# A change to a kernel

A Trainium2 kernel in Tile for eight cores. Each change is traced through the code before it is run; then its result is given, and at the end why.

## The inputs

From the reference program:

~~~python
kernel_name = 'mk_conv_seq_d1_conv_nhwc512_0f6552'
_drawn_inputs = setup_float32
def setup_float32(seed: int = 0):
    np.random.seed(seed)
    _w = jnp.asarray
    def _rec_inputs():
        import jax
        import jax.numpy as jnp
        _gk = jax.random.key(0)
        x = -0.0001748 + 1 * jax.random.normal(jax.random.fold_in(_gk, 1), (16, 30, 30, 512), jnp.float32)
        return x
    x = _rec_inputs()
    def _L0_conv_setup():
        import jax, jax.numpy as jnp
        import numpy as np
        D_MODEL = 512
        NUM_HEADS = 8
        BIAS_SIZE = 2 * 30 - 1
        LN_EPS = 1e-05
        def _spatial_bias_matrix(spatial_bias, H, W):
            idx = jnp.arange(H * W)
            hh, ww = (idx // W, idx % W)
            dist = jnp.abs(hh[:, None] - hh[None, :]) + jnp.abs(ww[:, None] - ww[None, :])
            return spatial_bias[:, 0][dist]
        key = jax.random.key(0)
        ks = jax.random.split(key, 12)
        d = D_MODEL
        s = 1.0 / np.sqrt(d)
        inp = {'x': jax.random.normal(ks[0], (16, 30, 30, d), dtype=jnp.float32), 'wq': jax.random.normal(ks[1], (d, d), dtype=jnp.float32) * s, 'bq': jnp.zeros((d,), jnp.float32), 'wk': jax.random.normal(ks[2], (d, d), dtype=jnp.float32) * s, 'bk': jnp.zeros((d,), jnp.float32), 'wv': jax.random.normal(ks[3], (d, d), dtype=jnp.float32) * s, 'bv': jnp.zeros((d,), jnp.float32), 'wo': jax.random.normal(ks[4], (d, d), dtype=jnp.float32) * s, 'bo': jnp.zeros((d,), jnp.float32), 'ln_gamma': jnp.ones((d,), jnp.float32), 'ln_beta': jnp.zeros((d,), jnp.float32), 'spatial_bias': jax.random.normal(ks[5], (BIAS_SIZE, BIAS_SIZE), dtype=jnp.float32) * 0.02}
        return inp
    _L0_conv_all = _L0_conv_setup()
    _L0_conv_in = {k: v for k, v in _L0_conv_all.items() if k in ('wq', 'bq', 'wk', 'bk', 'wv', 'bv', 'wo', 'bo', 'ln_gamma', 'ln_beta', 'spatial_bias', )}
    del _L0_conv_all
    return {
        "x": x,
        "L0_conv_wq": _L0_conv_in["wq"],
        "L0_conv_bq": _L0_conv_in["bq"],
        "L0_conv_wk": _L0_conv_in["wk"],
        "L0_conv_bk": _L0_conv_in["bk"],
        "L0_conv_wv": _L0_conv_in["wv"],
        "L0_conv_bv": _L0_conv_in["bv"],
        "L0_conv_wo": _L0_conv_in["wo"],
        "L0_conv_bo": _L0_conv_in["bo"],
        "L0_conv_ln_gamma": _L0_conv_in["ln_gamma"],
        "L0_conv_ln_beta": _L0_conv_in["ln_beta"],
        "L0_conv_spatial_bias": _L0_conv_in["spatial_bias"],
    }
def setup_float32(seed=0):
    import zlib
    import numpy as np
    out = dict(_drawn_inputs(seed))
    spreads = {'L0_conv_bq': (0.0, 0.8),
     'L0_conv_bk': (0.0, 2.0),
     'L0_conv_bv': (0.0, 0.1),
     'L0_conv_bo': (0.0, 0.1),
     'L0_conv_ln_gamma': (1.0, 0.2),
     'L0_conv_ln_beta': (0.0, 0.1)}
    factors = {'L0_conv_spatial_bias': 39.002}
    for name, (base, spread) in spreads.items():
        noise = np.random.default_rng([zlib.crc32(name.encode()), seed]).standard_normal(out[name].shape)
        drawn = base * np.exp(spread * noise) if base else spread * noise
        out[name] = jnp.asarray(drawn.astype(out[name].dtype))
    for name, factor in factors.items():
        out[name] = (out[name] * factor).astype(out[name].dtype)
    return out
def setup_inputs():
    return {k: jnp.asarray(v).astype(jnp.bfloat16) for k, v in setup_float32(0).items()}
~~~

## The kernel

This version passes the check below.

~~~python
import numpy as np
import concourse.bass as bass
import concourse.masks as masks
from concourse import mybir
from concourse.kernels.custom_comms.mesh import tile_mesh_allgather_device
from concourse.libnrt import ArmIdentity, get_dma_mask_from_physical
ACT = mybir.ActivationFunctionType
OP = mybir.AluOpType
BF = mybir.dt.bfloat16
F32 = mybir.dt.float32
EPS = 1e-5
DEN = (1e-12, 1e18)
BMAX = 30.0
NTOK, D, NKT, G = 900, 512, 7, 30
CN = 450
QT = [(0, 128), (128, 128), (256, 128), (384, 66)]
CH = [[(0, 450, QT), (450, 450, QT)],
      [(q, 128, [(0, 128)]) for q in range(0, 768, 128)] + [(q, 66, [(0, 66)]) for q in (768, 834)]]
XT = [[(q0 + t, m) for q0, _, tiles in CH[b] for t, m in tiles] for b in range(2)]
PIECES = [(0, 0, 4), (0, 4, 8)] + [(1, c, c + 1) for c in range(6)] + [(1, 6, 8)]
def kt_groups(n):
    g = 512 // n
    return [list(range(k, min(k + g, NKT))) for k in range(0, NKT, g)]
def piece_rows(b, t0, t1):
    return b * NTOK + XT[b][t0][0], sum(m for _, m in XT[b][t0:t1])
def input_shard_spec():
    return {"x": (("core_a", "core_b", "hbm"), None, None, None)}
def _rank_table():
    arms = [ArmIdentity(k, n=128) for k in range(128)]
    return {a.logical: a for a in arms}
def kernel(tc, ins, outs):
    nc = tc.nc
    x = ins["x"][:].rearrange("b h w d -> (b h w) d")
    out = outs[0][:].rearrange("b h w d -> (b h w) d")
    W = {n: ins[f"L0_conv_w{n}"] for n in "qkvo"}
    B = {n: ins[f"L0_conv_b{n}"] for n in "qkvo"}
    sbias = ins["L0_conv_spatial_bias"]
    by_rank = _rank_table()
    PE, DVE, ACTE, POOL, SP = nc.tensor, nc.vector, nc.scalar, nc.gpsimd, nc.sync
    groups = [list(range(8))]
    import contextlib
    with contextlib.ExitStack() as outer, contextlib.ExitStack() as es:
        keep = outer.enter_context(tc.tile_pool(name="keep", bufs=1))
        flag = keep.tile([1, 1], F32, name="flag")
        flags = keep.tile([1, 8, 1], F32, name="flags")
        cst = es.enter_context(tc.tile_pool(name="cst", bufs=1))
        ppool = es.enter_context(tc.tile_pool(name="pp", bufs=24))
        wk2 = es.enter_context(tc.tile_pool(name="wk2", bufs=2))
        wk3 = es.enter_context(tc.tile_pool(name="wk3", bufs=3))
        wk8 = es.enter_context(tc.tile_pool(name="wk8", bufs=8))
        ps_sc = es.enter_context(tc.tile_pool(name="ps_sc", bufs=2, space=bass.MemoryType.PSUM))
        ps_m = es.enter_context(tc.tile_pool(name="ps_m", bufs=4, space=bass.MemoryType.PSUM))
        dr = es.enter_context(tc.tile_pool(name="dr", bufs=1, space=bass.MemoryType.DRAM))
        land = [dr.tile([8, piece_rows(*p)[1], D], BF, name=f"land{i}", addr_space="Local")
                for i, p in enumerate(PIECES)]
        HT = dr.tile([G, 59 * G], BF, name="HT", addr_space="Local")
        xn = [cst.tile([128, 8, D], BF, name=f"xn{b}") for b in range(2)]
        wt = {n: cst.tile([128, 4, D], BF, name=f"w{n}") for n in "qkvo"}
        z = cst.tile([G, G], BF, name="z")
        ACTE.dma_start(out=z[:], in_=bass.AP(sbias, 0, [[59, G], [59, G]]))
        def load_x(b, eng):
            for i, n in ((0, 3), (3, 1), (4, 3), (7, 1)) if b == 0 else ((0, 6), (6, 1), (7, 1)):
                r0 = b * NTOK + XT[b][i][0]
                m = XT[b][i][1]
                eng.dma_start(out=xn[b][:m, i:i + n, :], in_=x[r0:r0 + n * m, :].rearrange("(t p) d -> p t d", p=m))
        load_x(0, SP)
        def load_w(n, eng, c0=0, c1=D):
            eng.dma_start(out=wt[n][:, :, c0:c1], in_=W[n][:, c0:c1].rearrange("(t p) o -> p t o", p=128))
        load_w("k", ACTE, 0, 128)
        load_w("q", ACTE, 0, 128)
        load_w("k", ACTE, 128)
        load_w("q", ACTE, 128)
        warm = cst.tile([128, 512], BF, name="warm")
        DVE.memset(warm[:], 0.0)
        dummy = cst.tile([128, 1], F32, name="dummy")
        ACTE.activation(dummy[:], warm[:, 0:1], ACT.Exp)
        ident = cst.tile([128, 128], BF, name="ident")
        masks.make_identity(nc, ident[:])
        perm = cst.tile([G, 59], BF, name="perm")
        POOL.memset(perm[:], 0.0)
        for sgn in (1, -1):
            POOL.affine_select(out=perm[:], in_=perm[:], compare_op=OP.not_equal, fill=1.0,
                               base=-29 * sgn, pattern=[[sgn, 59]], channel_multiplier=-1)
        bc = {}
        def bcast(name, src, eng):
            t = cst.tile([128, D], BF, name=name)
            eng.dma_start(out=t[:], in_=bass.AP(src, 0, [[0, 128], [1, D]]))
            bc[name] = t
        mask = cst.tile([32, 8], F32, name="mask")
        POOL.memset(mask[:], 1.0)
        POOL.affine_select(out=mask[:], in_=mask[:], compare_op=OP.is_ge, fill=0.0,
                           base=0, pattern=[[-4, 8]], channel_multiplier=1)
        POOL.affine_select(out=mask[:], in_=mask[:], compare_op=OP.is_ge, fill=0.0,
                           base=3, pattern=[[4, 8]], channel_multiplier=-1)
        neghalf = cst.tile([128, 1], F32, name="neghalf")
        POOL.memset(neghalf[:], -0.5)
        bqk = {}
        for n in "kq":
            raw = cst.tile([128, 4], BF, name=f"b{n}r")
            POOL.dma_start(out=raw[:], in_=B[n][:].rearrange("(t p) -> p t", p=128))
            bqk[n] = raw
        bcast("bv", B["v"], POOL)
        for n in "kq":
            raw = bqk[n]
            bqk[n] = cst.tile([128, 4], F32, name=f"b{n}f")
            POOL.tensor_copy(bqk[n][:], raw[:])
        E = cst.tile([128, NKT, NTOK], BF, name="E")
        EL = cst.tile([32, NTOK], BF, name="EL")
        hta = HT[:]
        def bias_table():
            zp = ps_m.tile([59, G], F32, name="m")
            PE.matmul(zp[:], perm[:], z[:], start=True, stop=True)
            r = cst.tile([59, 59], BF, name="rtab")
            ACTE.activation(r[:, 29:59], zp[:], ACT.Exp)
            DVE.tensor_copy(bass.AP(r[:].tensor, r[:].offset + 28, [list(r[:].ap[0]), [-1, 29]]), r[:, 30:59])
            hm = cst.tile([59, G, G], BF, name="hm")
            DVE.tensor_copy(hm[:], bass.AP(r[:].tensor, r[:].offset + 29, [list(r[:].ap[0]), [-1, G], [1, G]]))
            load_w("v", SP)
            SP.dma_start(out=bass.AP(hta.tensor, hta.offset, [[G, 59], [59 * G, G], [1, G]]), in_=hm[:])
            for t in (0, 4, 1, 5, 2, 6, 3):
                eng = SP if t < 4 else POOL
                k, end = t * 128, t * 128 + 128
                while k < end:
                    kh, kw = divmod(k, G)
                    n = min(G - kw, end - k)
                    eng.dma_start(
                        out=E[k - t * 128:k - t * 128 + n, t, :],
                        in_=bass.AP(hta.tensor, hta.offset + kw * 59 * G + (29 - kh) * G, [[59 * G, n], [1, NTOK]]))
                    k += n
            for h in range(8):
                SP.dma_start(out=EL[4 * h:4 * h + 4, :],
                             in_=bass.AP(hta.tensor, hta.offset + 26 * 59 * G, [[59 * G, 4], [1, NTOK]]))
            load_x(1, SP)
            bcast("bo", B["o"], SP)
            load_w("o", SP)
            bcast("ga", ins["L0_conv_ln_gamma"], SP)
            bcast("be", ins["L0_conv_ln_beta"], SP)
        ones = cst.tile([128, 1], BF, name="ones")
        POOL.memset(ones[:], 1.0)
        xT = [cst.tile([128, 4, NTOK], BF, name=f"xT{b}") for b in range(2)]
        QTt = [[cst.tile([128, NTOK], BF, name=f"Q{b}{j}") for j in range(4)] for b in range(2)]
        KTt = [[cst.tile([128, NTOK], BF, name=f"K{b}{j}") for j in range(4)] for b in range(2)]
        V = [cst.tile([128, NKT, 8, 66], BF, name=f"V{b}") for b in range(2)]
        VL = [cst.tile([128, 8, 66], BF, name=f"VL{b}") for b in range(2)]
        KL = [cst.tile([128, 4, 128], BF, name=f"KL{b}") for b in range(2)]
        PL = [cst.tile([128, NTOK], BF, name=f"PL{b}") for b in range(2)]
        R = cst.tile([128, 40, 8], F32, name="R")
        for b in range(2):
            POOL.memset(KL[b][:], 0.0)
            POOL.memset(VL[b][:], 0.0)
            POOL.memset(V[b][:, :, :, 64:65], 1.0)
            POOL.memset(PL[b][:], 0.0)
        POOL.memset(R[:], 1.0)
        clock, waiting = [0], []
        def later(steps, fn, *a):
            waiting.append((clock[0] + steps, len(waiting), fn, a))
        def step():
            clock[0] += 1
            for w in sorted([w for w in waiting if w[0] <= clock[0]], key=lambda w: w[:2]):
                waiting.remove(w)
                w[2](*w[3])
        def t_x(b, i):
            q0, p = XT[b][i]
            ps = ps_m.tile([128, 4, 128], BF, name="m")
            for d in range(4):
                PE.transpose(ps[:, d, :p], xn[b][:p, i, 128 * d:128 * d + 128], ident[:p, :p])
            o = xT[b][:, :, q0:q0 + p]
            if b == 0 and i % 2:
                later(1, ACTE.copy, o, ps[:, :, :p])
            else:
                later(1, DVE.tensor_copy, o, ps[:, :, :p])
        def add_bo(b, i):
            p = XT[b][i][1]
            POOL.tensor_tensor(xn[b][:p, i, :], xn[b][:p, i, :], bc["bo"][:p, :], OP.add)
        def proj(b, n, j, h):
            dst = (QTt if n == "q" else KTt)[b][j]
            ps = ps_m.tile([128, 512], F32, name="m")
            for d in range(4):
                PE.matmul(ps[:, :CN], wt[n][:, d, 128 * j:128 * j + 128], xT[b][:, d, h * CN:h * CN + CN],
                          start=d == 0, stop=d == 3)
            o = dst[:, h * CN:h * CN + CN]
            if n == "q" or b + j > 0:
                later(1, lambda: ACTE.activation(o, ps[:, :CN], ACT.Identity, bias=bqk[n][:, j:j + 1]))
            else:
                later(1, lambda: DVE.tensor_scalar(o, ps[:, :CN], bqk[n][:, j:j + 1], None, OP.add))
            if n == "k" and h == 1:
                for e in range(2):
                    later(3, POOL.tensor_copy, KL[b][64 * e:64 * e + 64, j, 8 * j + 4 * e:8 * j + 4 * e + 4],
                          dst[64 * e:64 * e + 64, 896:900])
        bvv = bc["bv"][:].rearrange("p (h d) -> p h d", h=8)
        def vproj(b, t):
            ps = ps_m.tile([128, 512], F32, name="m")
            for d in range(4):
                PE.matmul(ps[:], xT[b][:, d, 128 * t:128 * t + 128], wt["v"][:, d, :], start=d == 0, stop=d == 3)
            later(1, DVE.tensor_tensor, V[b][:, t, :, 0:64], ps[:].rearrange("p (h d) -> p h d", h=8), bvv, OP.add)
        xl = {}
        def xrep(b):
            xl[b] = cst.tile([128, 4, 32, 4], BF, name="xl")
            POOL.tensor_copy(xl[b][:], xT[b][:, :, 896:900].unsqueeze(2).to_broadcast([128, 4, 32, 4]))
        def vleft(b):
            ps = ps_m.tile([128, 512], F32, name="m")
            for d in range(4):
                PE.matmul(ps[:], xl[b][:, d, :, :].rearrange("p a b -> p (a b)"), wt["v"][:, d, :], start=d == 0, stop=d == 3)
            tmp = cst.tile([32, 8, 64], F32, name="vltmp")
            def evac():
                DVE.tensor_tensor(tmp[:], ps[0:32, :].rearrange("p (h d) -> p h d", h=8), bvv[0:32], OP.add)
                DVE.tensor_tensor(VL[b][0:32, :, 0:64], tmp[:], mask[:].unsqueeze(2).to_broadcast([32, 8, 64]), OP.mult)
                DVE.tensor_copy(VL[b][0:32, :, 64:65], mask[:].unsqueeze(2))
            later(1, evac)
        def sleft(b, c):
            ps = ps_m.tile([128, 512], F32, name="m")
            for j in range(4):
                PE.matmul(ps[:, :CN], KL[b][:, j, :], QTt[b][j][:, c * CN:c * CN + CN], start=j == 0, stop=j == 3)
            p = PL[b][:, c * CN:c * CN + CN]
            later(1, lambda: ACTE.activation(p[0:32, :], ps[0:32, :CN], ACT.Exp, scale=0.125))
            later(3, DVE.tensor_tensor, p[0:32, :], p[0:32, :], EL[:, c * CN:c * CN + CN], OP.mult)
        P = {}
        def score(u, ks):
            b, c, j = u
            q0, n, _ = CH[b][c]
            nk = len(ks)
            ps = ps_sc.tile([128, 2, 512], F32, name="sc")
            p = ppool.tile([128, 2, 512], BF, name="P")
            for i, k in enumerate(ks):
                P[u, k] = (p, i * n)
                for h in range(2):
                    PE.matmul(ps[:, h, i * n:i * n + n], KTt[b][j][64 * h:64 * h + 64, 128 * k:128 * k + 128],
                              QTt[b][j][64 * h:64 * h + 64, q0:q0 + n], start=True, stop=True)
            ACTE.activation(p[:, :, :nk * n], ps[:, :, :nk * n], ACT.Exp, scale=0.125)
            on_pool = (ks[0] == 4 and j < 3 if c < 6 else c == 6 and j % 2 == 0) if nk > 1 else ks[0] in (2, 5)
            eng = POOL if on_pool else DVE
            if nk == 1:
                return (eng.tensor_tensor, p[:, :, :n], p[:, :, :n],
                        E[:, ks[0], q0:q0 + n].unsqueeze(1).to_broadcast([128, 2, n]), OP.mult)
            pv = p[:, :, :nk * n].rearrange("p h (k q) -> p h k q", k=nk)
            return (eng.tensor_tensor, pv, pv,
                    E[:, ks[0]:ks[0] + nk, q0:q0 + n].unsqueeze(1).to_broadcast([128, 2, nk, n]), OP.mult)
        ctx = {}
        ctxT = {}
        def av(u, half):
            b, c, j = u
            cq0, n, tiles = CH[b][c]
            if half == 0:
                ctx[u] = wk3.tile([128, 4, 128], BF, name="ctx") if len(tiles) > 1 else wk8.tile([128, 1, 128], BF, name="ctxs")
            pst = ps_m.tile([128, 512], F32, name="m")
            ps = pst[:, 0:260].rearrange("p (a h d) -> p a h d", a=2, h=2)
            mine = tiles[2 * half:2 * half + 2]
            for qi, (q0, m) in enumerate(mine):
                PE.matmul(ps[:m, qi, :, :], PL[b][:, cq0 + q0:cq0 + q0 + m], VL[b][:, 2 * j:2 * j + 2, 0:65],
                          start=qi == 0, stop=False, skip_group_check=True)
            for qi, (q0, m) in enumerate(mine):
                for h in range(2):
                    for kt in range(NKT):
                        p, o = P[u, kt]
                        PE.matmul(ps[:m, qi, h, :], p[:, h, o + q0:o + q0 + m], V[b][:, kt, 2 * j + h, 0:65],
                                  start=False, stop=kt == NKT - 1, skip_group_check=True)
            rr = R[:, units.index(u), 4 * half:4 * half + 4].rearrange("p (a h) -> p a h", a=2)
            if len(mine) == 2 and mine[1][1] == 128:
                groups = [(0, 2, 128)]
            else:
                groups = [(a, a + 1, m) for a, (_, m) in enumerate(mine)]
            def evac():
                for a0, a1, m in groups:
                    DVE.reciprocal(rr[:m, a0:a1, :], ps[:m, a0:a1, :, 64])
                    DVE.tensor_tensor(
                        ctx[u][:m, 2 * half + a0:2 * half + a1, :].rearrange("p a (h d) -> p a h d", h=2),
                        ps[:m, a0:a1, :, 0:64],
                        rr[:m, a0:a1, :].unsqueeze(3).to_broadcast([m, a1 - a0, 2, 64]), OP.mult)
            later(1, evac)
        def ctr(u):
            b, c, j = u
            _, n, tiles = CH[b][c]
            if (b, c) not in ctxT:
                ctxT[b, c] = (wk2.tile([128, 4, CN], BF, name="ctxT") if len(tiles) > 1
                                 else wk3.tile([128, 4, 128], BF, name="ctxTs"))
            ps = ps_m.tile([128, 512], BF, name="m")
            for qt, (q0, m) in enumerate(tiles):
                PE.transpose(ps[:, q0:q0 + m], ctx[u][:m, qt, :], ident[:m, :m])
            later(1, DVE.tensor_copy, ctxT[b, c][:, j, :n], ps[:, :n])
        def oproj(b, c, qt):
            cq0, _, tiles = CH[b][c]
            q0, m = tiles[qt]
            i = [t for t, _ in XT[b]].index(cq0 + q0)
            tail = b == 1 and c >= 6
            ps = ps_sc.tile([128, 2, 512], F32, name="sc")[:, 0, :] if tail else ps_m.tile([128, 512], F32, name="m")
            for j in range(4):
                PE.matmul(ps[:m, :], ctxT[b, c][:, j, q0:q0 + m], wt["o"][:, j, :], start=j == 0, stop=j == 3 and not tail)
            st = wk3.tile([128, 6], F32, name="st")
            mv = wk3.tile([128, 2], F32, name="mv")
            rs = wk3.tile([128, 2], F32, name="rs")
            if tail:
                PE.matmul(ps[:m, :], ident[:m, :m], xn[b][:m, i, :], start=False, stop=True)
                rt = ps
            else:
                rt = wk3.tile([128, D], F32, name="rt")
                later(1, DVE.tensor_tensor, rt[:m, :], ps[:m, :], xn[b][:m, i, :], OP.add)
            yt = wk3.tile([128, D], BF, name="yt")
            def stats():
                DVE.bn_stats(st[:m, :], rt[:m, :])
                DVE.bn_aggr(mv[:m, :], st[:m, :])
            on_pool = (b, c) != (0, 0) and not tail
            def rstd():
                POOL.tensor_scalar(rs[:m, 0:1], mv[:m, 1:2], EPS, None, OP.add)
                POOL.tensor_tensor(rs[:m, 0:1], rs[:m, 0:1], neghalf[:m, :], OP.pow)
                if on_pool:
                    POOL.tensor_scalar(yt[:m, :], rt[:m, :], mv[:m, 0:1], rs[:m, 0:1], OP.subtract, OP.mult)
                else:
                    POOL.tensor_scalar(rs[:m, 1:2], mv[:m, 0:1], rs[:m, 0:1], -1.0, OP.mult, OP.mult)
            def norm():
                ACTE.activation(yt[:m, :], rt[:m, :], ACT.Identity, bias=rs[:m, 1:2], scale=rs[:m, 0:1])
            def scale():
                DVE.tensor_tensor(yt[:m, :], yt[:m, :], bc["ga"][:m, :], OP.mult)
                DVE.tensor_tensor(xn[b][:m, i, :], yt[:m, :], bc["be"][:m, :], OP.add)
            if tail:
                stats()
                rstd()
                norm()
                scale()
                return
            later(2, stats)
            later(4, rstd)
            if not on_pool:
                later(7, norm)
            later(9, scale)
        outk = out.rearrange("(k r) d -> k r d", k=8)
        def send(cc, i):
            b, t0, t1 = PIECES[i]
            r0, n = piece_rows(*PIECES[i])
            parts, at = [], 0
            for m in (128, 66):
                ts = [t for t in range(t0, t1) if XT[b][t][1] == m]
                if ts:
                    parts.append((at, m, m * len(ts), xn[b][:m, ts[0]:ts[-1] + 1, :]))
                    at += m * len(ts)
            def rows(ap, p):
                return ap.rearrange("(t p) d -> p t d", p=p)
            for arm in tc.SwitchCoreId([mybir.EngineType.Pool, mybir.EngineType.SP], n=128):
                rank = arm.logical % 8
                base = arm.logical - rank
                if rank == 0:
                    if i == 0:
                        cc.wait_entry_barrier(synchronizes=[l[:] for l in land] + [flags[:]])
                    for p0, p, pn, src in parts:
                        SP.dma_start(out=rows(out[r0 + p0:r0 + p0 + pn, :], p), in_=src)
                    cnt = sum(len(parts) *
                              get_dma_mask_from_physical(by_rank[base + k].pa.phys, arm.pa.phys).bit_count()
                              for k in range(1, 8))
                    cc.wait_inc(cc.sems[i], cnt, acquire=[land[i][:]])
                    SP.dma_start(out=outk[1:8, r0:r0 + n, :], in_=land[i][1:8, :, :])
                else:
                    dst = by_rank[base].pa
                    kw = dict(remote_sem=cc.sems[i], pid=dst.pnc, routing_id=dst.rid,
                              dma_engine_mask=get_dma_mask_from_physical(arm.pa.phys, dst.phys))
                    for p0, p, pn, src in parts:
                        cc.remote_dma(rows(land[i][rank, p0:p0 + pn, :], p), src, **kw)
        okn = cst.tile([128, 3], BF, name="okn")
        POOL.memset(okn[:], 0.0)
        NR1 = 24
        def check(col):
            v, m, lo, hi = ((R[:, :NR1, :].rearrange("p u e -> p (u e)"), 128, 1 / DEN[1], 1 / DEN[0]),
                            (z[:], G, -BMAX, BMAX),
                            (R[:, NR1:, :].rearrange("p u e -> p (u e)"), 128, 1 / DEN[1], 1 / DEN[0]))[col]
            o = cst.tile([m, v.shape[1]], F32, name=f"ok{col}")
            DVE.tensor_scalar(o[:], v, lo, None, OP.is_ge)
            DVE.scalar_tensor_tensor(o[:], v, hi, o[:], OP.is_le, OP.mult)
            with nc.allow_low_precision("a count up to 192"):
                DVE.tensor_reduce(okn[:m, col:col + 1], o[:], mybir.AxisListType.X, OP.add)
        def tell(cc):
            check(2)
            fp = ps_m.tile([1, 512], F32, name="m")
            PE.matmul(fp[:, 0:3], ones[:], okn[:], start=True, stop=True)
            DVE.tensor_reduce(flag[:], fp[:, 0:3], mybir.AxisListType.X, OP.add)
            cc.remote_dma_broadcast_einops(flags[:], flag[:], remote_sem=cc.sems[len(PIECES)], repeat="R p f -> S p R f")
        units = [(b, c, j) for b in range(2) for c in range(len(CH[b])) for j in range(4)]
        kts = [(u, k) for u in units for k in kt_groups(CH[u[0]][u[1]][1])]
        bursts = [kts[i:i + 2] for i in range(0, len(kts), 2)]
        unit_start, unit_end = {}, {}
        for i, bu in enumerate(bursts):
            for u, k in bu:
                unit_start.setdefault(u, i)
                unit_end[u] = i
        with tc.collective(replica_groups=groups, shared_outs=[l[:] for l in land] + [flags[:]], sems=len(PIECES) + 1) as cc:
            with tc.manual_schedule(engines={mybir.EngineType.PE, mybir.EngineType.DVE, mybir.EngineType.Activation,
                                                  mybir.EngineType.Pool, mybir.EngineType.SP}):
                wp = ps_m.tile([128, 512], F32, name="m")
                for i in range(8):
                    PE.matmul(wp[:], warm[:, 0:128], warm[:], start=True, stop=True)
                for i in range(4):
                    t_x(0, i)
                    step()
                step()
                bias_table()
                for i in range(4, 8):
                    t_x(0, i)
                    step()
                for n, h in (("k", 0), ("q", 0), ("k", 1), ("q", 1)):
                    proj(0, n, 0, h)
                    step()
                xrep(0)
                F = []
                def add(name, dl, cost, pre, fn, *a):
                    F.append((dl, len(F), name, cost, pre, fn, a))
                for j in range(1, 4):
                    for n in "kq":
                        for h in range(2):
                            add((n, 0, j, h), unit_start[(0, 0, j)] - 2, 0.95, [], proj, 0, n, j, h)
                for b in range(2):
                    first = 2 if b == 0 else unit_start[(1, 0, 0)] - 2
                    for t in range(NKT):
                        add(("v", b, t), first + t * (1 if b == 0 else 0.7), 1.08, [(("x", b, 7), 2)], vproj, b, t)
                    if b:
                        add(("xl", b), first - 3, 0.0, [(("x", b, 7), 2)], xrep, b)
                    add(("vl", b), first + (6.5 if b == 0 else 4), 1.08, [(("xl", b), 2)], vleft, b)
                for i in range(8):
                    add(("x", 1, i), unit_start[(0, 1, 1)] + i / 4, 0.27, [(("u", (0, 0, 1)), 2)], t_x, 1, i)
                for j in range(4):
                    for n in "kq":
                        for h in range(2):
                            add((n, 1, j, h), unit_start[(1, 0, j)] - 4 + j, 0.95, [(("x", 1, 7), 2)], proj, 1, n, j, h)
                for b in range(2):
                    for c in range(2):
                        for i in range(4):
                            add(("bo", b, 4 * c + i), unit_start[(0, 0, 3) if b == 0 else (0, 1, 2)] + (2 if b == 0 else 1) * (4 * c + i), 0.0,
                                [(("x", b, 7), 2), (("u", (0, 0, 2)), 2)], add_bo, b, 4 * c + i)
                        pre = [((n, b, j, 1), 2) for n in "kq" for j in range(4)]
                        add(("sl", b, c), (unit_end[(0, c, 0)] + (4 if c == 0 else -2)) if b == 0 else unit_start[(1, 0, 3)] + c, 0.95, pre, sleft, b, c)
                nb = len(bursts)
                OPDL = {(0, 0): unit_end[(0, 0, 3)] + 9, (0, 1): unit_end[(0, 1, 3)] + 8}
                for ui, u in enumerate(units):
                    b, c, j = u
                    tiles = CH[b][c][2]
                    big = len(tiles) > 1
                    lag = 2 if big else (4, 4, 4, 3, 3, 3, 2, 2)[c]
                    dl = unit_end[u] + (7 if big else lag + 2)
                    q0, n, _ = CH[b][c]
                    pre = [(("u", u), lag)] + [(("sl", b, h), 3) for h in range(2) if q0 < h * CN + CN and q0 + n > h * CN] + [
                        (("v", b, NKT - 1), 2), (("vl", b), 2)]
                    nh = (len(tiles) + 1) // 2
                    for h in range(nh):
                        add(("av", u, h), dl + 0.1 * h, 1.1 if big else 0.55, pre, av, u, h)
                    add(("ct", u), dl + (1.2 if big else 3 if c < 3 else 1), 0.27 if big else 0.1,
                        [(("av", u, nh - 1), 1 if big or c >= 3 else 2)], ctr, u)
                    if j == 3:
                        for qt in range(len(tiles)):
                            odl = OPDL[b, c] + 2 * qt if big else dl + (5 if c < 3 else 2.1)
                            add(("op", b, c, qt), odl, 1.08, [(("ct", (b, c, jj)), 1 if big or c >= 3 else 2) for jj in range(4)] + (
                                    [(("u", units[-1]), 0)] if b == 1 and c >= 6 else []),
                                oproj, b, c, qt)
                        last = [t for t, _ in XT[b]].index(CH[b][c][0] + tiles[-1][0])
                        for i, (pb, t0, t1) in enumerate(PIECES):
                            if (pb, t1 - 1) == (b, last):
                                add(("send", i), (OPDL[b, c] + 2 * len(tiles) - 1.5) if big else dl + (5.1 if c < 3 else 2.2), 0.0,
                                    [(("op", b, c, len(tiles) - 1), 0)], later, 12 if c < 6 else 0, send, cc, i)
                add(("ok", 1), 20, 0.0, [], check, 1)
                add(("ok", 0), unit_end[(1, 4, 3)], 0.0, [(("av", units[NR1 - 1], 0), 2)], check, 0)
                add(("tell",), nb + 30, 0.0, [(("av", units[-1], 0), 1), (("ok", 0), 0), (("ok", 1), 0)], tell, cc)
                F.sort()
                early = sum(f[3] for f in F if f[0] < 32)
                emitted = {("x", 0, 7): -9, ("xl", 0): -9, ("k", 0, 0, 1): -9, ("q", 0, 0, 1): -9}
                complete = set(emitted)
                done = 0.0
                def ready(f, i):
                    return all(p in complete and (i is None or emitted[p] + lag <= i) for p, lag in f[4])
                def run(f, i):
                    F.remove(f)
                    before = list(waiting)
                    f[5](*f[6])
                    emitted[f[2]] = i
                    new = [w[0] - clock[0] for w in waiting if w not in before]
                    if new:
                        later(max(new), complete.add, f[2])
                    else:
                        complete.add(f[2])
                    if f[3]:
                        step()
                        if mults and mults[0][0] <= i:
                            multiply()
                    return f[3]
                mults = []
                def multiply():
                    _, u, end, m = mults.pop(0)
                    m[0](*m[1:])
                    if end:
                        complete.add(("u", u))
                for i, bu in enumerate(bursts):
                    done0 = done
                    for u, k in bu:
                        mults.append((i + (3 if i < 2 else 2 if i < 5 else 1), u, NKT - 1 in k, score(u, k)))
                        if NKT - 1 in k:
                            emitted["u", u] = i
                    step()
                    while F:
                        due = next((f for f in F if f[0] <= i and ready(f, None)), None)
                        cand = next((f for f in F if ready(f, i)), None)
                        if due is not None:
                            done += run(due, i)
                        elif cand is not None and (done < early * (i + 1) / 32 if i < 30 else done < done0 + 2.2):
                            done += run(cand, i)
                        else:
                            break
                    while mults and mults[0][0] <= i:
                        multiply()
                while mults:
                    multiply()
                while F:
                    f = next((f for f in F if ready(f, None)), None)
                    if f is None:
                        step()
                    else:
                        run(f, nb + 9)
                while waiting:
                    step()
                cc.wait_inc(cc.sems[len(PIECES)], 16, acquire=[flags[:]])
        es.close()
        total = keep.tile([1, 1], F32, name="total")
        DVE.tensor_reduce(total[:], flags[:].rearrange("p r f -> p (r f)"), mybir.AxisListType.X, OP.add)
        totali = keep.tile([1, 1], mybir.dt.int32, name="totali")
        DVE.tensor_scalar(totali[:], total[:], -1.0, 8.0 * (128 * 40 * 8 + G * G), OP.mult, OP.add)
        unsafe = nc.values_load(totali[:], skip_runtime_bounds_check_because="it is only compared with 0")
        with tc.If(unsafe > 0):
            exact(tc, ins, out, groups)
def exact(tc, ins, out, groups):
    nc = tc.nc
    PE, DVE, ACTE, POOL, SP = nc.tensor, nc.vector, nc.scalar, nc.gpsimd, nc.sync
    x = ins["x"][:].rearrange("b h w d -> (b h w) d")
    T, NT = 100, 9
    with tc.tile_pool(name="xc", bufs=1) as cst, tc.tile_pool(name="xw", bufs=2) as wk, \
            tc.tile_pool(name="xs", bufs=1, space=bass.MemoryType.PSUM) as ps1, \
            tc.tile_pool(name="xp", bufs=2, space=bass.MemoryType.PSUM) as ps2, \
            tc.tile_pool(name="xd", bufs=1, space=bass.MemoryType.DRAM) as dr:
        res = dr.tile([2 * NTOK, D], BF, name="res", addr_space="Local")
        every = dr.tile([8, 2 * NTOK, D], BF, name="every", addr_space="Local")
        HT = dr.tile([G, 59 * G], BF, name="HTx", addr_space="Local")
        BM = dr.tile([NTOK, NTOK], BF, name="BM", addr_space="Local")
        wt = {}
        for n in "qkvo":
            wt[n] = cst.tile([128, 4, D], BF, name=f"xw{n}")
            SP.dma_start(out=wt[n][:], in_=ins[f"L0_conv_w{n}"][:, :].rearrange("(t p) o -> p t o", p=128))
        bqk = {}
        for n in "qk":
            raw = cst.tile([128, 4], BF, name=f"xb{n}r")
            SP.dma_start(out=raw[:], in_=ins[f"L0_conv_b{n}"][:].rearrange("(t p) -> p t", p=128))
            bqk[n] = cst.tile([128, 4], F32, name=f"xb{n}")
            DVE.tensor_copy(bqk[n][:], raw[:])
        bc = {}
        for n in ("bv", "bo", "ln_gamma", "ln_beta"):
            bc[n] = cst.tile([T, D], BF, name=f"x{n}")
            SP.dma_start(out=bc[n][:], in_=bass.AP(ins[f"L0_conv_{n}"], 0, [[0, T], [1, D]]))
        ident = cst.tile([128, 128], BF, name="xident")
        masks.make_identity(nc, ident[:])
        neghalf = cst.tile([T, 1], F32, name="xneghalf")
        POOL.memset(neghalf[:], -0.5)
        perm = cst.tile([G, 59], BF, name="xperm")
        POOL.memset(perm[:], 0.0)
        for sgn in (1, -1):
            POOL.affine_select(out=perm[:], in_=perm[:], compare_op=OP.not_equal, fill=1.0,
                               base=-29 * sgn, pattern=[[sgn, 59]], channel_multiplier=-1)
        z = cst.tile([G, G], BF, name="xz")
        SP.dma_start(out=z[:], in_=bass.AP(ins["L0_conv_spatial_bias"], 0, [[59, G], [59, G]]))
        zp = ps2.tile([128, 512], F32, name="t")
        PE.matmul(zp[:59, :G], perm[:], z[:], start=True, stop=True)
        r = cst.tile([59, 59], BF, name="xr")
        DVE.tensor_copy(r[:, 29:59], zp[:59, :G])
        DVE.tensor_copy(bass.AP(r[:].tensor, r[:].offset + 28, [list(r[:].ap[0]), [-1, 29]]), r[:, 30:59])
        hm = cst.tile([59, G, G], BF, name="xhm")
        DVE.tensor_copy(hm[:], bass.AP(r[:].tensor, r[:].offset + 29, [list(r[:].ap[0]), [-1, G], [1, G]]))
        hta = HT[:]
        SP.dma_start(out=bass.AP(hta.tensor, hta.offset, [[G, 59], [59 * G, G], [1, G]]), in_=hm[:])
        SP.dma_start(out=BM[:].rearrange("(a k) q -> k a q", k=G),
                     in_=bass.AP(hta.tensor, hta.offset + 29 * G, [[59 * G, G], [-G, G], [1, NTOK]]))
        xT = cst.tile([128, 4, NTOK], BF, name="xxT")
        qk = {n: cst.tile([128, 4, NTOK], BF, name=f"x{n}T") for n in "qk"}
        V = cst.tile([T, NT, D], BF, name="xV")
        with tc.For_i(0, 2) as b:
            with tc.For_i(0, NT) as i:
                xt = wk.tile([T, D], BF, name="xt")
                SP.dma_start(out=xt[:], in_=x[bass.ds(b * NTOK + i * T, T), :])
                tp = ps2.tile([128, 4, 128], BF, name="t")
                for d in range(4):
                    PE.transpose(tp[:, d, :T], xt[:, 128 * d:128 * d + 128], ident[:T, :T])
                xs = wk.tile([128, 4, T], BF, name="xs")
                DVE.tensor_copy(xs[:], tp[:, :, :T])
                DVE.tensor_copy(xT[:, :, bass.ds(i * T, T)], xs[:])
                vp = ps2.tile([128, 512], F32, name="t")
                for d in range(4):
                    PE.matmul(vp[:T, :], xs[:, d, :], wt["v"][:, d, :], start=d == 0, stop=d == 3)
                DVE.tensor_tensor(V[:, bass.ds(i, 1), :].rearrange("p a d -> p (a d)"), vp[:T, :], bc["bv"][:], OP.add)
            for n in "qk":
                for j in range(4):
                    for h in range(2):
                        pp = ps2.tile([128, 512], F32, name="t")
                        for d in range(4):
                            PE.matmul(pp[:, :CN], wt[n][:, d, 128 * j:128 * j + 128], xT[:, d, h * CN:h * CN + CN],
                                      start=d == 0, stop=d == 3)
                        DVE.tensor_scalar(qk[n][:, j, h * CN:h * CN + CN], pp[:, :CN], bqk[n][:, j:j + 1], None, OP.add)
            with tc.For_i(0, NT) as i:
                qs = wk.tile([128, 4, T], BF, name="qs")
                DVE.tensor_copy(qs[:], qk["q"][:, :, bass.ds(i * T, T)])
                bias = wk.tile([T, NTOK], BF, name="bias")
                SP.dma_start(out=bias[:], in_=BM[bass.ds(i * T, T), :])
                xt = wk.tile([T, D], BF, name="xt")
                SP.dma_start(out=xt[:], in_=x[bass.ds(b * NTOK + i * T, T), :])
                ctx = wk.tile([T, D], BF, name="xctx")
                for h in range(8):
                    p0, j = 64 * (h % 2), h // 2
                    sp = ps1.tile([128, 2, 512], F32, name="s")
                    for c in range(2):
                        PE.matmul(sp[:T, c, :CN], qs[p0:p0 + 64, j, :], qk["k"][p0:p0 + 64, j, c * CN:c * CN + CN],
                                  start=True, stop=True)
                    s = wk.tile([T, NTOK], F32, name="xsc")
                    DVE.scalar_tensor_tensor(s[:].rearrange("p (c k) -> p c k", c=2), sp[:T, :, :CN], 0.125,
                                             bias[:].rearrange("p (c k) -> p c k", c=2), OP.mult, OP.add)
                    mx = wk.tile([T, 1], F32, name="mx")
                    DVE.tensor_reduce(mx[:], s[:], mybir.AxisListType.X, OP.max)
                    DVE.tensor_scalar(mx[:], mx[:], -1.0, None, OP.mult)
                    p = wk.tile([T, NTOK], BF, name="xp")
                    ACTE.activation(p[:], s[:], ACT.Exp, bias=mx[:])
                    den = wk.tile([T, 1], F32, name="den")
                    DVE.tensor_reduce(den[:], p[:], mybir.AxisListType.X, OP.add)
                    DVE.reciprocal(den[:], den[:])
                    pT = wk.tile([T, NT, T], BF, name="pT")
                    for k0 in range(0, NT, 3):
                        tp = ps2.tile([128, 4, 128], BF, name="t")
                        for k in range(3):
                            PE.transpose(tp[:T, k, :T], p[:, (k0 + k) * T:(k0 + k) * T + T], ident[:T, :T])
                        DVE.tensor_copy(pT[:, k0:k0 + 3, :], tp[:T, 0:3, :T])
                    ap = ps2.tile([128, 512], F32, name="a")
                    for k in range(NT):
                        PE.matmul(ap[:T, :64], pT[:, k, :], V[:, k, 64 * h:64 * h + 64], start=k == 0, stop=k == NT - 1)
                    DVE.tensor_scalar(ctx[:, 64 * h:64 * h + 64], ap[:T, :64], den[:], None, OP.mult)
                tp = ps2.tile([128, 4, 128], BF, name="t")
                for d in range(4):
                    PE.transpose(tp[:, d, :T], ctx[:, 128 * d:128 * d + 128], ident[:T, :T])
                cT = wk.tile([128, 4, T], BF, name="cT")
                DVE.tensor_copy(cT[:], tp[:, :, :T])
                op = ps2.tile([128, 512], F32, name="a")
                for d in range(4):
                    PE.matmul(op[:T, :], cT[:, d, :], wt["o"][:, d, :], start=d == 0, stop=d == 3)
                rt = wk.tile([T, D], F32, name="xrt")
                DVE.tensor_tensor(rt[:], op[:T, :], xt[:], OP.add)
                DVE.tensor_tensor(rt[:], rt[:], bc["bo"][:], OP.add)
                st = wk.tile([T, 6], F32, name="xst")
                DVE.bn_stats(st[:], rt[:])
                mv = wk.tile([T, 2], F32, name="xmv")
                DVE.bn_aggr(mv[:], st[:])
                rs = wk.tile([T, 1], F32, name="xrs")
                POOL.tensor_scalar(rs[:], mv[:, 1:2], EPS, None, OP.add)
                POOL.tensor_tensor(rs[:], rs[:], neghalf[:], OP.pow)
                DVE.tensor_scalar(rt[:], rt[:], mv[:, 0:1], rs[:], OP.subtract, OP.mult)
                DVE.tensor_tensor(rt[:], rt[:], bc["ln_gamma"][:], OP.mult)
                o = wk.tile([T, D], BF, name="xo")
                DVE.tensor_tensor(o[:], rt[:], bc["ln_beta"][:], OP.add)
                SP.dma_start(out=res[bass.ds(b * NTOK + i * T, T), :], in_=o[:])
        tile_mesh_allgather_device(tc, every[:], res[:], replica_groups=groups)
        SP.dma_start(out=out.rearrange("(k r) d -> k r d", k=8), in_=every[:])
~~~

## The check

Each version is built for the chip and then run in the instruction-level simulator with its race detector on. The run must end, and the outputs must be finite and agree with the reference within bounds. A version can fail by a data race, a semaphore race, a deadlock, NaN or inf, wrong values, a read of memory that it has not written, or a refusal by the build. The simulator fills memory that was never written with NaN and refuses most reads of bytes that still belong to an earlier tile. Tile gives a tile its slot at its first write; tiles of one tag take their slots in the order in which the code first writes them, while other ready work may be reordered; a deadlock over slots is found when the kernel is built. The race detector takes semaphore waits and drains, with what follows from them, as order. Queue order serves between TensorE's matmuls and transposes, except in the row-tile case below; on another engine it does not order a compute instruction's write after an earlier compute instruction's read, whatever the distance. It also counts as data races, when nothing orders them, two engines on one PSUM bank and 32-partition quadrant, reads included; two matmuls from different row tiles of one tiling mode into one bank and quadrant; and two Pool instructions in which different Q7 cores both read or both write the same 16 partitions, the cores being counted from each operand's start partition. A wait on an engine's compute instruction covers its earlier compute instructions. Most reads of SBUF or PSUM bytes last written under another tensor's name are refused, padding included.

## Change 1, to the kernel above

~~~diff
--- before.py
+++ after.py
@@ -277,51 +277,65 @@
             for qt, (q0, m) in enumerate(tiles):
                 PE.transpose(ps[:, q0:q0 + m], ctx[u][:m, qt, :], ident[:m, :m])
             later(1, DVE.tensor_copy, ctxT[b, c][:, j, :n], ps[:, :n])
+        def av2(u):
+            b, c, j = u
+            pair = [(b, c, j - 1), u]
+            q0, n, _ = CH[b][c]
+            ctx[u] = wk8.tile([128, 256], BF, name="ctxs")
+            pst = ps_m.tile([128, 512], F32, name="m")
+            ps = pst[:, 0:260].rearrange("p (h d) -> p h d", h=4)
+            PE.matmul(ps[:n], PL[b][:, q0:q0 + n], VL[b][:, 2 * j - 2:2 * j + 2, 0:65],
+                      start=True, stop=False, skip_group_check=True)
+            for h in range(4):
+                for kt in range(NKT):
+                    p, o = P[pair[h // 2], kt]
+                    PE.matmul(ps[:n, h, :], p[:, h % 2, o:o + n], V[b][:, kt, 2 * j - 2 + h, 0:65],
+                              start=False, stop=kt == NKT - 1, skip_group_check=True)
+            rr = R[:, units.index(u), 0:4]
+            def evac():
+                DVE.reciprocal(rr[:n], ps[:n, :, 64])
+                DVE.tensor_tensor(ctx[u][:n, :].rearrange("p (h d) -> p h d", h=4), ps[:n, :, 0:64],
+                                  rr[:n].unsqueeze(2).to_broadcast([n, 4, 64]), OP.mult)
+            later(1, evac)
+        def ctr2(u):
+            b, c, j = u
+            n = CH[b][c][1]
+            if (b, c) not in ctxT:
+                ctxT[b, c] = wk3.tile([128, 4, 128], BF, name="ctxTs")
+            pst = ps_m.tile([128, 512], BF, name="m")
+            ps = pst[:, 0:2 * n].rearrange("p (j q) -> p j q", j=2)
+            for e in range(2):
+                PE.transpose(ps[:, e, :], ctx[u][:n, 128 * e:128 * e + 128], ident[:n, :n])
+            later(1, DVE.tensor_copy, ctxT[b, c][:, j - 1:j + 1, :n], ps)
         def oproj(b, c, qt):
             cq0, _, tiles = CH[b][c]
             q0, m = tiles[qt]
             i = [t for t, _ in XT[b]].index(cq0 + q0)
-            tail = b == 1 and c >= 6
-            ps = ps_sc.tile([128, 2, 512], F32, name="sc")[:, 0, :] if tail else ps_m.tile([128, 512], F32, name="m")
+            ps = ps_m.tile([128, 512], F32, name="m")
             for j in range(4):
-                PE.matmul(ps[:m, :], ctxT[b, c][:, j, q0:q0 + m], wt["o"][:, j, :], start=j == 0, stop=j == 3 and not tail)
+                PE.matmul(ps[:m, :], ctxT[b, c][:, j, q0:q0 + m], wt["o"][:, j, :], start=j == 0, stop=j == 3 and b == 0)
             st = wk3.tile([128, 6], F32, name="st")
             mv = wk3.tile([128, 2], F32, name="mv")
-            rs = wk3.tile([128, 2], F32, name="rs")
-            if tail:
+            rs = wk3.tile([128, 1], F32, name="rs")
+            yt = wk3.tile([128, D], F32, name="yt")
+            if b == 1:
                 PE.matmul(ps[:m, :], ident[:m, :m], xn[b][:m, i, :], start=False, stop=True)
                 rt = ps
             else:
-                rt = wk3.tile([128, D], F32, name="rt")
+                rt = yt
                 later(1, DVE.tensor_tensor, rt[:m, :], ps[:m, :], xn[b][:m, i, :], OP.add)
-            yt = wk3.tile([128, D], BF, name="yt")
             def stats():
                 DVE.bn_stats(st[:m, :], rt[:m, :])
                 DVE.bn_aggr(mv[:m, :], st[:m, :])
-            on_pool = (b, c) != (0, 0) and not tail
+                DVE.scalar_tensor_tensor(yt[:m, :], rt[:m, :], mv[:m, 0:1], bc["ga"][:m, :], OP.subtract, OP.mult)
             def rstd():
-                POOL.tensor_scalar(rs[:m, 0:1], mv[:m, 1:2], EPS, None, OP.add)
-                POOL.tensor_tensor(rs[:m, 0:1], rs[:m, 0:1], neghalf[:m, :], OP.pow)
-                if on_pool:
-                    POOL.tensor_scalar(yt[:m, :], rt[:m, :], mv[:m, 0:1], rs[:m, 0:1], OP.subtract, OP.mult)
-                else:
-                    POOL.tensor_scalar(rs[:m, 1:2], mv[:m, 0:1], rs[:m, 0:1], -1.0, OP.mult, OP.mult)
-            def norm():
-                ACTE.activation(yt[:m, :], rt[:m, :], ACT.Identity, bias=rs[:m, 1:2], scale=rs[:m, 0:1])
+                POOL.tensor_scalar(rs[:m, :], mv[:m, 1:2], EPS, None, OP.add)
+                POOL.tensor_tensor(rs[:m, :], rs[:m, :], neghalf[:m, :], OP.pow)
             def scale():
-                DVE.tensor_tensor(yt[:m, :], yt[:m, :], bc["ga"][:m, :], OP.mult)
-                DVE.tensor_tensor(xn[b][:m, i, :], yt[:m, :], bc["be"][:m, :], OP.add)
-            if tail:
-                stats()
-                rstd()
-                norm()
-                scale()
-                return
-            later(2, stats)
-            later(4, rstd)
-            if not on_pool:
-                later(7, norm)
-            later(9, scale)
+                DVE.scalar_tensor_tensor(xn[b][:m, i, :], yt[:m, :], rs[:m, :], bc["be"][:m, :], OP.mult, OP.add)
+            lags = (2, 4, 6) if b == 0 else (1, 3, 4) if c < 5 else (1, 1, 2)
+            for lag, fn in zip(lags, (stats, rstd, scale)):
+                later(lag, fn)
         outk = out.rearrange("(k r) d -> k r d", k=8)
         def send(cc, i):
             b, t0, t1 = PIECES[i]
@@ -430,30 +444,30 @@
                     b, c, j = u
                     tiles = CH[b][c][2]
                     big = len(tiles) > 1
-                    lag = 2 if big else (4, 4, 4, 3, 3, 3, 2, 2)[c]
+                    lag = 2 if big else (3, 3, 3, 3, 3, 3, 2, 2)[c]
                     dl = unit_end[u] + (7 if big else lag + 2)
                     q0, n, _ = CH[b][c]
                     pre = [(("u", u), lag)] + [(("sl", b, h), 3) for h in range(2) if q0 < h * CN + CN and q0 + n > h * CN] + [
                         (("v", b, NKT - 1), 2), (("vl", b), 2)]
                     nh = (len(tiles) + 1) // 2
-                    for h in range(nh):
-                        add(("av", u, h), dl + 0.1 * h, 1.1 if big else 0.55, pre, av, u, h)
-                    add(("ct", u), dl + (1.2 if big else 3 if c < 3 else 1), 0.27 if big else 0.1,
-                        [(("av", u, nh - 1), 1 if big or c >= 3 else 2)], ctr, u)
+                    if big:
+                        for h in range(nh):
+                            add(("av", u, h), dl + 0.1 * h, 1.1, pre, av, u, h)
+                        add(("ct", u), dl + 1.2, 0.27, [(("av", u, nh - 1), 1)], ctr, u)
+                    elif j % 2:
+                        pre = pre + [(("u", (b, c, j - 1)), lag)]
+                        add(("av", u, 0), dl, 1.1, pre, av2, u)
+                        add(("ct", u), dl + (2 if c < 5 else 1), 0.2, [(("av", u, 0), 1)], ctr2, u)
                     if j == 3:
                         for qt in range(len(tiles)):
-                            odl = OPDL[b, c] + 2 * qt if big else dl + (5 if c < 3 else 2.1)
-                            add(("op", b, c, qt), odl, 1.08, [(("ct", (b, c, jj)), 1 if big or c >= 3 else 2) for jj in range(4)] + (
-                                    [(("u", units[-1]), 0)] if b == 1 and c >= 6 else []),
+                            odl = OPDL[b, c] + 2 * qt if big else dl + (4 if c < 5 else 2.1)
+                            add(("op", b, c, qt), odl, 1.08, [(("ct", (b, c, jj)), 1) for jj in range(4) if big or jj % 2],
                                 oproj, b, c, qt)
                         last = [t for t, _ in XT[b]].index(CH[b][c][0] + tiles[-1][0])
                         for i, (pb, t0, t1) in enumerate(PIECES):
                             if (pb, t1 - 1) == (b, last):
-                                add(("send", i), (OPDL[b, c] + 2 * len(tiles) - 1.5) if big else dl + (5.1 if c < 3 else 2.2), 0.0,
-                                    [(("op", b, c, len(tiles) - 1), 0)], later, 12 if c < 6 else 0, send, cc, i)
-                add(("ok", 1), 20, 0.0, [], check, 1)
-                add(("ok", 0), unit_end[(1, 4, 3)], 0.0, [(("av", units[NR1 - 1], 0), 2)], check, 0)
-                add(("tell",), nb + 30, 0.0, [(("av", units[-1], 0), 1), (("ok", 0), 0), (("ok", 1), 0)], tell, cc)
+                                add(("send", i), (OPDL[b, c] + 2 * len(tiles) - 1.5) if big else dl + (4.1 if c < 5 else 2.2), 0.0,
+                                    [(("op", b, c, len(tiles) - 1), 0)], later, 8 if big else 5 if c < 5 else 3, send, cc, i)
                 F.sort()
                 early = sum(f[3] for f in F if f[0] < 32)
                 emitted = {("x", 0, 7): -9, ("xl", 0): -9, ("k", 0, 0, 1): -9, ("q", 0, 0, 1): -9}
~~~

### Trace

1. Hunks in diff order.
 - `av2(u)`, new: a unit pair in one `ps_m` bank (`m`), `ctx[u]` as `ctxs` [128, 256] in `wk8`, `R[:, idx, 0:4]`.
 - `ctr2(u)`, new: two transposes into one `m` bank, then a copy into `ctxT[b, c][:, j - 1:j + 1, :n]`.
 - `oproj`: always `ps_m`; for b == 1 the residual goes through PE and `rt = ps`; `rs` becomes [128, 1]; `yt` becomes F32 and doubles as `rt` for b == 0; `norm` is gone; new lags.
 - Scheduling: `lag` tuple, `av2`/`ctr2` for odd j only, new `op` and `send` deadlines.
 - The three `add` lines for `("ok", 1)`, `("ok", 0)` and `("tell",)` are removed.

2. `av2` shapes. For j = 1, `VL[b][:, 0:4, 0:65]` gives 4 × 65 = 260 columns, matching `pst[:, 0:260]` viewed as (h 4, d 65); for j = 3 it is heads 4 to 7. The head in V is `2 * j - 2 + h`: 0..3, then 4..7. `pair[h // 2]` is unit j-1 for h = 0, 1 and unit j for h = 2, 3; `h % 2` picks the half. 260 fp32 is 1040 bytes, inside one 2 KiB bank. The first matmul has `start=True` over all 260 columns and later ones `start=False`; the Trainium skill's PSUM page says such a matmul then adds where the written bit is set. The values close.

3. `R`: only odd units write columns 0:4 on n partitions, and `rr` is read back only in the same `evac`. `POOL.memset(R[:], 1.0)` filled the rest. The multiply has one PSUM input, `ps[:n, :, 0:64]`, and an SBUF `rr`; legal for VectorE.

4. `ctr2`: for n = 66 the second transpose starts at bf16 element 66, byte 132, a multiple of 4, with an even run. 2n is at most 256 elements, 512 bytes. The input `ctx[u][:n, 128 * e:128 * e + 128]` was written by `evac`, whose 256 columns cover both e. The copy writes [128, 2, n] into slots j-1 and j: 0, 1 then 2, 3. `oproj` reads all four after `ct` of jj = 1 and 3. Closed.

5. `oproj`: for b == 1 the chain is four matmuls with `stop` False, then the identity matmul with `stop=True`, adding `xn[b][:m, i, :]`, which `add_bo` already raised by bo. `stats` computes (rt - mean) * ga into F32 `yt`, and `scale` computes yt * rs + be. That is the layer norm in another order. Each `scalar_tensor_tensor` has at most one PSUM tensor. In place with b == 0 (`rt = yt`), the same elements are read and written. Values close.

6. Does slot use of `yt` lock? For b == 0 a tile lives from lag 1 to lag 6, in 3 slots; deadlines are two bursts apart, and each burst plus each costed run makes a step. Formerly `rt` lived from 1 to 7 for (0, 0) with the same three slots; for (0, 1) its last reader was at 4, and is now at 6. A fourth `oproj` would have to follow within about three steps of the first; candidates may be pulled ahead of deadline, so this is a possible concern and not shown. For b == 1, chunks are four units apart and lags are at most 4. `ps_m` for b == 1 is last read by `stats` at lag 1, so its slot is given back like the others.

7. Does the Python loop end? `pre` for `av2` names `("u", (b, c, j - 1))`, put in `complete` by `multiply`; `("ct", u)` waits on `("av", u, 0)`; `op` for small chunks waits on odd `ct` only. No surviving entry names an even `av` or `ct`, or `ok`. Every `send` is queued behind its `op`. The list empties and tracing finishes.

8. Space: `rt` of 3 × 2048 bytes goes, `yt` grows by 3 × 1024, `ctxs` by 8 × 256 = 2048: a net fall of 1024 bytes per partition. PSUM stays 2 × 2 + 4 × 1 = 8 banks.

9. Removed adds. Which waits went with them? `tell(cc)` is the only caller of
 `cc.remote_dma_broadcast_einops(flags[:], flag[:], remote_sem=cc.sems[len(PIECES)], ...)`.
 Its only use was `add(("tell",), ..., tell, cc)`, now deleted. `check` is likewise called by nothing but the removed adds and `tell`. No new line calls either.
 The wait is still there after the `while waiting` loop, outside every hunk:
 `cc.wait_inc(cc.sems[len(PIECES)], 16, acquire=[flags[:]])`.

10. Can something else raise that semaphore? `PIECES` has 2 + 6 + 1 = 9 entries, so the index is 9, the tenth of `sems=len(PIECES) + 1`. `send(cc, i)` uses `cc.sems[i]` with i from 0 to 8, both in `wait_inc` and in `remote_sem`. The entry barrier names buffers for synchronising, and no printed line gives it semaphore 9. So the increments directed to semaphore 9 number zero on every core, where 16 are needed. First core, middle core, last core: each runs the same unconditional line, and each waits at 0.

11. Could another failure precede this? `flags` is read by the reduction into `total` only after the acquire, so the unwritten read is behind the stuck wait. `flag` itself is now neither written nor read. `okn` is only memset. The sends to rank 0 and rank 0's output stores can proceed, and they release nothing for semaphore 9. Whether the builder notices the missing incrementer or the simulator stops on it, the outcome is the same kind of hang. The Trainium skill's page on debugging hangs puts an unsatisfiable semaphore wait first among kernel-level causes.

12. Weighing. The arithmetic, PSUM grouping, transposes and space of the new pairing close. The slot order of `yt` under early-pulled `oproj` is only a possible worry, and would also show as a deadlock. The certain fault is the deleted `tell`: the final wait for 16 on `cc.sems[9]` has no increment left, on every schedule and every core. The forecast is a deadlock.

Verdict before the run: it deadlocks (chance of passing: 2 in 100).

### Result

The version deadlocked.

~~~text
concourse.bass_interp.DeadlockException: Deadlock detected!
 Core 3 deadlocked waiting for Sem113 (DVE_88), sem=293 is_ge 295 in instruction I-4960
 Core 3 deadlocked waiting for Sem113 (DVE_88), sem=293 is_ge 295 in instruction I-4957
~~~

## Trying a fix

Step 9 found it. In the message, DVE_88 stands at 293 on core 3; the two Vector instructions still missing from 295 are the reductions into `total` and `totali`, held by the count of 16. The three deleted `add` lines must return; dropping the wait would discard the range check.

~~~diff
--- before.py
+++ after.py
@@ -469,4 +469,7 @@
                                 add(("send", i), (OPDL[b, c] + 2 * len(tiles) - 1.5) if big else dl + (4.1 if c < 5 else 2.2), 0.0,
                                     [(("op", b, c, len(tiles) - 1), 0)], later, 8 if big else 5 if c < 5 else 3, send, cc, i)
+                add(("ok", 1), 20, 0.0, [], check, 1)
+                add(("ok", 0), unit_end[(1, 4, 3)], 0.0, [(("av", units[NR1 - 1], 0), 2)], check, 0)
+                add(("tell",), nb + 30, 0.0, [(("av", units[-1], 0), 1), (("ok", 0), 0), (("ok", 1), 0)], tell, cc)
                 F.sort()
                 early = sum(f[3] for f in F if f[0] < 32)
~~~

Eight senders add 2 each, giving 16. Both named `av` entries still exist: units 23 and 39 have j = 3. Columns of `R` that `av2` leaves alone hold 1, so the expected count stays true. The check tiles and one `m` bank return to a space total that fell by 1024 bytes. The remaining risk is a race or wrong value in the new pairing that the deadlock hid, which looks small. Chance of passing: 88 in 100.

The patched version passed the check.

The run confirms that restoring the three `add` lines cures the hang, with three slots for `yt` and the rest of the pairing as changed; it was not run on a chip. It gives up no part of the pairing. One slip in the cause: "the reductions into `total` and `totali`" is one reduction; `totali` comes from `DVE.tensor_scalar`. "must return" is too strong: `check` and `tell` could be called from another place. The message gives only the counter, so which two Vector instructions are missing is read from the code. The range check was already gone with the three lines; dropping `wait_inc` as well would let the reduction read `flags` unwritten. "Columns of `R` that `av2` leaves alone hold 1" is false for b = 0, whose columns `av` fills with reciprocals; the expected count needs those in range too.

## Why change 1 failed

The deciding rule is from the tools: by default `wait_inc` executes nothing, and this core's later accesses to the acquired buffer wait for the announced count. Before the change, the `("tell",)` entry supplied that count to every core through `cc.remote_dma_broadcast_einops`. After it nothing sends that count, so the reduction of `flags` never starts. A chip would hang too: the Trainium skill's page on debugging hangs lists unsatisfiable semaphore waits as a cause.

The trace in hindsight. The forecast was right, for the real cause: steps 9 and 10 decided it.

Step 9 calls the `wait_inc` line "The wait", and step 10 says each core "runs the same unconditional line, and each waits at 0". False: that line executes nothing. The `tensor_reduce` of `flags` is what the 0 on slot 9 holds.

Step 3, "only odd units write columns 0:4", is false for b = 0: all 8 of its units write columns 0:4 and 4:8 through `av`. Odd units only holds for b = 1.

Step 5 takes it as given that `add_bo` already ran; `op` has no prerequisite on `bo`, so only deadlines suggest it, untraced. The patched version gave values within the bounds.

Step 7's "No surviving entry names an even `av` or `ct`" is false for b = 0 too: its even units keep both, and the `op` entries there wait on all four `ct`. Those entries exist, so the list still empties.

Step 8's "net fall of 1024 bytes per partition" leaves out the three `ok` tiles of `check`, which go as well: 768, 120 and 512 bytes before padding. They return with the patch.

The doubt about `yt` in step 6 did not come true: the patched version keeps the three slots and passed. Such a deadlock over slots would have been found when the kernel was built, whereas this one appeared in the simulator, on semaphore waits.

To carry over. When a change deletes scheduled entries, look for each deleted call's semaphore increments and check that every announced `wait_inc` count on that slot still has its senders.
